# Graph attention with residual, then a top-2 routed SiLU expert feed-forward

A Trainium2 kernel in raw Bass, and a series of changes to it. Each change is traced through the code, then its result is given.

The kernel first runs a software pipeline over the G graphs: `run_steps` gives PE, ACT, DVE and Pool the same steps t, and each step works on several graphs at different stages of normalisation, attention, residual and routing. The two banks of `misc_bank` swap the roles m0 and m1 every step, and routing is done for groups of four graphs (QUAD), from logits through top-2 choice and ranks to slots and gates. Pool then scatters each token's row into the DRAM tensor `slots`, while ACT and DVE split the expert weights into a high and a low part. A second pipeline, around `run_tiles`, loads tiles of 128 rows, applies the expert whose weight columns are read from a table, and scatters the scaled results, which are finally added to the residual. The engines are ordered by counting semaphores, each wait naming the count it needs.

## The inputs

The reference program's inputs, by name, type and shape:

~~~text
x: float32 [64, 128, 128]
adj: float32 [64, 128, 128]
L0_gnn_Wq: float32 [128, 128]
L0_gnn_bq: float32 [128]
L0_gnn_Wk: float32 [128, 128]
L0_gnn_bk: float32 [128]
L0_gnn_Wv: float32 [128, 128]
L0_gnn_bv: float32 [128]
L0_gnn_Wo: float32 [128, 128]
L0_gnn_bo: float32 [128]
L0_ffn_gate_w: float32 [128, 16]
L0_ffn_gate_b: float32 [16]
L0_ffn_w1: float32 [16, 128, 256]
L0_ffn_w2: float32 [16, 128, 256]
L0_ffn_w3: float32 [16, 256, 128]
~~~

## The kernel

This version passes the check below. Parts that the changes do not touch are left out, as marked.

~~~python
from contextlib import ExitStack
import concourse.bass as bass
from concourse import mybir
F32 = mybir.dt.float32
F32R = mybir.dt.float32r
BF16 = mybir.dt.bfloat16
I32 = mybir.dt.int32
U32 = mybir.dt.uint32
ALU = mybir.AluOpType
ACT = mybir.ActivationFunctionType
AX = mybir.AxisListType
P = 128
EPS = 1e-5
NEG = -9000000000000000.0
QUAD = 4
def static(v):
    return isinstance(v, int)
def wait(eng, sem, count):
    if not static(count) or count > 0:
        eng.wait_ge(sem, count)
def graph_attention_moe(nc, x, adj, wq, bq, wk, bk, wv, bv, wo, bo, gate_w, gate_b, w1, w2, w3, out):
    G, N, D = x.shape
    E, _, HID = w1.shape
    HEADS = 8
    HD = D // HEADS
    assert N == P and D == P and HID == 2 * P and HD == 16 and G % QUAD == 0
    QSCALE = float(HD) ** -0.5
    TOKENS = G * N
    TOPK = 2
    REGION = TOKENS + P
    ROW = D + 2
    NT_MAX = TOPK * TOKENS // P + E - 1
    RING = 16
    NT = -(-NT_MAX // RING) * RING
    FILL_ROW = E * REGION
    UP, DOWN = 2 * HID, 2 * D
    CHUNK = 4
    PAIRS = 8
    LAG = 4
    TILE_LOOP = RING + LAG
    NCHUNK = G // CHUNK
    X_FIRST = min(3 * CHUNK, G)
    STATS, APPLY, XT, QKV = 5, 4, 3, 2
    T_FIRST = -STATS
    T_LOOP = 14
    T_LOOP_END = T_LOOP + (G - STATS - T_LOOP) // QUAD * QUAD
    T_LAST = G - QUAD + 13
    assert T_LOOP_END > T_LOOP
    PIECE = E * UP // 64
    SPLIT_FIRST = X_FIRST - 2
    SPLIT_STEPS = T_LOOP_END - SPLIT_FIRST + (E * UP - (T_LOOP_END - SPLIT_FIRST) * PIECE) // (2 * PIECE)
    assert E * UP == G * N and UP == 2 * DOWN and SPLIT_FIRST < T_LOOP and SPLIT_FIRST + SPLIT_STEPS < T_LAST
    assert (T_LOOP_END - SPLIT_FIRST) % 2 == 0
    xs = nc.dram_tensor("slots", (E * REGION + P, ROW), F32, kind="Internal").ap()
    ys = nc.dram_tensor("expert_rows", (TOPK * TOKENS, D), F32, kind="Internal").ap()
    with ExitStack() as ctx:
        def sb(name, shape, dt=F32):
            return ctx.enter_context(nc.sbuf_tensor(name, shape, dt))
        def sem(name):
            return ctx.enter_context(nc.semaphore(name))
        bank = [ctx.enter_context(nc.psum_tensor(f"bank{i}", [P, 512], F32)) for i in range(8)]
        score_bank, pt_bank, misc_bank = bank[0:4], bank[4:6], bank[6:8]
        with ExitStack() as first_use:
            adj_all = first_use.enter_context(nc.sbuf_tensor("adj_all", [P, G * N], F32))
            w12_sb = first_use.enter_context(nc.sbuf_tensor("w12_sb", [P, E * UP], F32))
# ... lines 66 to 139 left out
        def wait_apart(eng, semaphore, count):
            if static(count) and count <= 0:
                return
            eng.wait_ge(semaphore, count)
            eng.sem_inc(s["apart"], 1)
        def cols(tensor, g, width=D):
            return tensor[:, g * width:(g + 1) * width] if static(g) else tensor[:, bass.ds(g * width, width)]
        def kept_at(g):
            return x2n_kept[:, g % 16, :] if static(g) else x2n_kept[:, bass.ds(g % 16, 1), :].squeeze(1)
        def live(g):
            return not static(g) or 0 <= g < G
        def upto(count, most=G):
            return min(count, most) if static(count) else count
        def run_steps(eng, step):
            for t in range(T_FIRST, T_LOOP):
                step(t, t % QUAD)
            with eng.Fori(T_LOOP, T_LOOP_END - QUAD + 1, QUAD) as t:
                for k in range(QUAD):
                    step(t + k, (T_LOOP + k) % QUAD)
            for t in range(T_LOOP_END, T_LAST + 1):
                step(t, t % QUAD)
        def run_tiles(eng, tile_step):
            first, last = -2, NT + 3
            start = TILE_LOOP
            end = start + (NT - 2 - start) // RING * RING
            for t in range(first, start):
                tile_step(t, t % RING)
            with eng.Fori(start, end - RING + 1, RING) as t:
                for k in range(RING):
                    tile_step(t + k, (start + k) % RING)
            for t in range(end, last):
                tile_step(t, t % RING)
        def piece_of(t):
            i = t - SPLIT_FIRST
            if not static(i):
                return bass.ds(i * PIECE, PIECE)
            late = max(t - T_LOOP_END, 0)
            first = (i + late) * PIECE
            return slice(first, first + (2 if t >= T_LOOP_END else 1) * PIECE) if 0 <= i < SPLIT_STEPS else None
        SCATTER_STEPS = {3: (11, (0,)), 0: (12, (1,)), 1: (13, (2, 3)), 2: (0, ())}
        def quad_of(t, offset):
            if static(t):
                q = (t - offset) // QUAD
                return q if 0 <= q < G // QUAD else None
            return t
        def quad_count(t, offset, each=1):
            if static(t):
                return each * ((t - offset) // QUAD + 1)
            return (t - (offset - QUAD)) * each // QUAD if each % QUAD else (t - (offset - QUAD)) * (each // QUAD)
        block = ctx.enter_context(nc.Block())
        @block.sync
        def _(sp):
            x_v = x.rearrange("g n d -> n g d")
            adj_v = adj.rearrange("g n m -> n g m")
            xa = x_all[:, :].rearrange("p (g d) -> p g d", d=D)
            aa = adj_all[:, :].rearrange("p (g d) -> p g d", d=N)
            sp.dma_start(xa[:, 0:X_FIRST, :], x_v[:, 0:X_FIRST, :]).then_inc(s["x_first_loaded"], 16)
            for dst, src in ((wq_sb, wq), (wk_sb, wk), (wv_sb, wv), (wo_sb, wo), (gw_sb, gate_w)):
                sp.dma_start(dst[:, :], src).then_inc(s["small_loaded"], 16)
            for j, src in ((0, bq), (1, bk), (2, bv)):
                sp.dma_start(bqkv[:, j:j + 1], src.rearrange("(p a) -> p a", a=1)).then_inc(s["small_loaded"], 16)
            for dst, src in ((bo_bc, bo), (gb_bc, gate_b)):
                sp.dma_start(dst[:, :], src.rearrange("(a d) -> a d", a=1).to_broadcast([P, dst.shape[1]])
                             ).then_inc(s["small_loaded"], 16)
            sp.dma_start(aa[:, 0:X_FIRST, :], adj_v[:, 0:X_FIRST, :]).then_inc(s["adj_first_loaded"], 16)
            sp.dma_start(xa[:, X_FIRST:G, :], x_v[:, X_FIRST:G, :]).then_inc(s["x_rest_loaded"], 16)
            sp.dma_start(aa[:, X_FIRST:G, :], adj_v[:, X_FIRST:G, :]).then_inc(s["adj_rest_loaded"], 16)
            w12_v = w12_sb[:, :].rearrange("p (e n) -> p e n", e=E)
            sp.dma_start(w12_v[:, :, 0:HID], w1.rearrange("e d h -> d e h")).then_inc(s["experts_loaded"], 16)
            sp.dma_start(w12_v[:, :, HID:UP], w2.rearrange("e d h -> d e h")).then_inc(s["experts_loaded"], 16)
            w3_v = w3_sb[:, :].rearrange("p (e n) -> p e n", e=E)
            for c in range(2):
                sp.dma_start(w3_v[:, :, c * D:(c + 1) * D],
                             w3[:, c * P:(c + 1) * P, :].rearrange("e p o -> p e o")).then_inc(s["experts_loaded"], 16)
            sp.wait_ge(s["const_made"], 1)
            sp.dma_start(xs[FILL_ROW:FILL_ROW + P, :], fill[:, :]).then_inc(s["regions_filled"], 16)
            sp.wait_ge(s["free_i_done"], 1)
            behind = [sp.alloc_register(f"behind{e}") for e in range(E)]
            sp.load(behind, next_free_i[0:1, 0:E])
            for e in range(E):
                first = sp.snap(behind[e], min_val=e * REGION, max_val=e * REGION + TOKENS)
                sp.dma_start(xs[bass.ds(first, P), :], fill[:, :]).then_inc(s["regions_filled"], 16)
            for u in range(QUAD):
                sp.wait_ge(scattered[u], 16 * TOPK * (G // QUAD))
            sp.wait_ge(s["regions_filled"], 16 * (E + 1))
            sp.wait_ge(s["table_done"], 2)
            def load_tile(t, u, first_lap):
                if not first_lap:
                    wait_apart(sp, tile_scattered[u], t - u)
                row = sp.value_load(row_at[0:1, bass.ds(t, 1)], min_val=0, max_val=FILL_ROW)
                sp.dma_start(tile_in[:, u, :], xs[bass.ds(row, P), :]).then_inc(tile_loaded[u], 16)
            for t in range(RING):
                load_tile(t, t, True)
            with sp.Fori(RING, NT - RING + 1, RING) as t:
                for k in range(RING):
                    load_tile(t + k, k, False)
            for u in range(RING):
                sp.wait_ge(tile_scattered[u], 16 * (NT // RING))
            ys_v = ys[0:TOPK * TOKENS, :].rearrange("(c g p k) d -> c p g (k d)", g=CHUNK, p=P, k=TOPK)
            out_v = out.rearrange("(c g) n d -> c n g d", g=CHUNK)
            for c in range(min(PAIRS, NCHUNK)):
                sp.dma_start(pair_rows[:, c % PAIRS], ys_v[c]).then_inc(pair_loaded[c % PAIRS], 16)
            for c in range(NCHUNK):
                sp.wait_ge(s["out_done"], c + 1)
                if c + PAIRS < NCHUNK:
                    sp.dma_start(pair_rows[:, c % PAIRS], ys_v[c + PAIRS]).then_inc(pair_loaded[c % PAIRS], 16)
                sp.dma_start(out_v[c], xa[:, c * CHUNK:(c + 1) * CHUNK, :]).then_inc(s["sum_done"], 16)
            sp.wait_ge(s["sum_done"], 16 * NCHUNK)
        @block.gpsimd
        def _(pool):
# ... lines 250 to 276 left out
            g_.affine_select(out=head_of[:, :], in_=head_of[:, :], compare_op=ALU.is_ge, fill=0.0, base=0,
                             pattern=[[-HD, HEADS]], channel_multiplier=1).then_inc(s["const_zeroed"], 1)
            pool.wait_ge(s["const_zeroed"], 2)
            g_.affine_select(out=head_of[:, :], in_=head_of[:, :], compare_op=ALU.is_ge, fill=0.0, base=HD - 1,
                             pattern=[[HD, HEADS]], channel_multiplier=-1).then_inc(s["const_made"], 1)
            pool.wait_ge(s["bias_done"], 1)
            def step(t, k):
                if live(t + STATS) or live(t - 2):
                    b = (k + 1) % 2
                    if live(t + STATS):
                        wait_apart(pool, s["mv1_done"], t + STATS + 1)
                    if live(t - 2):
                        wait_apart(pool, s["mv2_done"], t - 1)
                    g_.tensor_scalar(var_eps[:, b, :], mean_var[:, b, :, 1], EPS, None, ALU.add
                                     ).then_inc(s["eps_done"], 1)
                    wait_apart(pool, s["eps_done"], t - T_FIRST + 1)
                    g_.tensor_tensor(rstd[:, b, :], var_eps[:, b, :], neg_half[:, :], ALU.pow
                                     ).then_inc(s["rstd_done"], 1)
                g = t + XT
                if live(g):
                    pool.wait_ge(s["xn_done"], g + 1)
                    g_.tensor_tensor(cols(x_all, g), cols(x_all, g), bo_bc[:, :], ALU.add).then_inc(s["x_bo_done"], 1)
                offset, us = SCATTER_STEPS[k]
                if k in (3, 1) and quad_of(t, offset) is not None:
                    q, half = quad_count(t, offset), slice(0, 2) if k == 3 else slice(2, 4)
                    made = (t - 9) // 2
                    if k == 3:
                        pool.wait_ge(s["gates_done"], q)
                        pool.wait_ge(s["slot_done"], q)
                        wait_apart(pool, s["dest_done"], quad_count(t, offset + QUAD))
                    for u in range(half.start, half.stop):
                        wait_apart(pool, scattered[u], quad_count(t, offset + QUAD, 16 * TOPK))
                    g_.tensor_copy(rows[:, half, :, D], gates[:, half, :])
                    g_.tensor_copy(rows[:, half, :, D + 1].bitcast(I32), dest[:, half, :])
                    g_.tensor_copy(slot_out[:, half, :], slot[:, half, :]).then_inc(s["rows_made"], 1)
                    wait_apart(pool, s["rows_made"], made)
                    if k == 1:
                        g_.tensor_scalar(dest[:, :, :], dest[:, :, :], float(QUAD * P * TOPK), None, ALU.add
                                         ).then_inc(s["dest_done"], 1)
                if us and quad_of(t, offset) is not None:
                    for u in us:
                        g = t - offset + u if static(t) else t + (u - offset)
                        wait_apart(pool, s["row_data"], g + 1)
                        for c in range(TOPK):
                            g_.indirect_dma_start(
                                out=xs, out_offset=bass.IndirectOffsetOnAxis(ap=slot_out[:, u, c:c + 1], axis=0),
                                in_=rows[:, u, c, :], in_offset=None,
                                bounds_check=FILL_ROW - 1, oob_is_err=False).then_inc(scattered[u], 16)
            run_steps(pool, step)
            def scatter_tile(t, u):
                wait_apart(pool, s["tile_out_done"], t + 1)
                g_.indirect_dma_start(
                    out=ys, out_offset=bass.IndirectOffsetOnAxis(ap=tile_in[:, u, D + 1:D + 2].bitcast(I32), axis=0),
                    in_=tile_out[:, u, :], in_offset=None,
                    bounds_check=TOPK * TOKENS - 1, oob_is_err=False).then_inc(tile_scattered[u], 16)
            with pool.Fori(0, NT - RING + 1, RING) as t:
                for u in range(RING):
                    scatter_tile(t + u, u)
        @block.vector
        def _(dve):
            v = nc.vector
            dve.wait_ge(s["const_made"], 1)
            v.memset(q_pairs[:, :, :, :], 0.0)
            v.tensor_reduce(parity[:, :], head_of[:, :].rearrange("p (j a) -> p a j", a=2), AX.X, ALU.add
# ... lines 341 to 348 left out
            dve.wait_ge(s["bias_psum"], 1)
            v.tensor_tensor(bo_bc[:, :], misc_bank[0][:, 0:D], bo_bc[:, :], ALU.add).then_inc(s["bias_done"], 1)
            dve.wait_ge(s["x_first_loaded"], 16)
            def mark_absent(first, last):
                v.tensor_scalar(no_edge[:, first * N:last * N], adj_all[:, first * N:last * N], 0.0, None, ALU.is_le
                                ).then_inc(s["mask_done"], 1)
            def route_top2(t, k):
                wait_apart(dve, s["logit_done"], t - 3)
                v.max(top_val[:, k, :], logits[:, k, :]).then_inc(s["top_val_done"], 1)
                wait_apart(dve, s["top_val_done"], t - 3)
                v.max_index(top_idx[:, k, :], top_val[:, k, :], logits[:, k, :]).then_inc(s["top_idx_done"], 1)
                if k == 3:
                    if quad_of(t, 11) is not None:
                        dve.wait_ge(s["gap_exp_done"], quad_count(t, 11))
                    v.tensor_tensor(gap[:, :], top_val[:, :, 1], top_val[:, :, 0], ALU.subtract
                                    ).then_inc(s["gap_done"], 1)
            def route_onehot(t):
                dve.wait_ge(s["top_idx_done"], t - 4)
                v.tensor_copy(top_f[:, :].rearrange("p (u c) -> p u c", c=TOPK), top_idx[:, :, 0:TOPK]
                              ).then_inc(s["top_f_done"], 1)
                dve.wait_ge(s["top_f_done"], quad_count(t, 8))
                v.tensor_tensor(onehot[:, :, :, :].rearrange("p u c e -> p (u c) e"),
                                expert_iota[:, :].unsqueeze(1).to_broadcast([P, QUAD * TOPK, E]),
                                top_f[:, :].unsqueeze(2).to_broadcast([P, QUAD * TOPK, E]), ALU.is_equal
                                ).then_inc(s["onehot_done"], 1)
                dve.wait_ge(s["onehot_done"], quad_count(t, 8))
                v.tensor_tensor(chosen[:, :, :], onehot[:, :, 0, :], onehot[:, :, 1, :], ALU.add
                                ).then_inc(s["chosen_done"], 1)
            def route_places(t, misc):
                q = quad_count(t, 10)
                rank = misc[:, 256:256 + (QUAD + 1) * E].rearrange("p (u e) -> p u e", e=E)
                dve.wait_ge(s["rank_psum"], q)
                wait(dve, s["free_done"], quad_count(t, 10 + QUAD))
                v.tensor_tensor(place[:, :, :], rank[:, 0:QUAD, :],
                                next_free[:, :].unsqueeze(1).to_broadcast([P, QUAD, E]), ALU.add
                                ).then_inc(s["place_done"], 1)
                dve.wait_ge(s["place_done"], q)
                v.tensor_tensor(next_free[:, :], rank[:, QUAD, :], next_free[:, :], ALU.add).then_inc(s["free_done"], 1)
            def route_slots(t):
                q = quad_count(t, 10)
                for c in range(TOPK):
                    hot = v.tensor_tensor(place_hot[:, :, c, :], onehot[:, :, c, :], place[:, :, :], ALU.mult)
                hot.then_inc(s["place_hot_done"], 1)
                dve.wait_ge(s["place_hot_done"], q)
                wait(dve, s["rows_made"], quad_count(t, 10 + QUAD, 2))
                with nc.allow_low_precision(reason="whole numbers below 2^24, exact in float32 and int32"):
                    v.tensor_reduce(slot[:, :, :].rearrange("p u c -> p (u c)"),
                                    place_hot[:, :, :, :].rearrange("p u c e -> p (u c) e"), AX.X, ALU.add
                                    ).then_inc(s["slot_done"], 1)
            def route_gates(t):
                q = quad_count(t, 9)
                wait(dve, s["rows_made"], quad_count(t, 9 + QUAD, 2))
                dve.wait_ge(s["gap_exp_done"], q)
                v.tensor_scalar(gap_den[:, :], gap_exp[:, :], 1.0, None, ALU.add).then_inc(s["gap_den_done"], 1)
                dve.wait_ge(s["gap_den_done"], q)
                v.reciprocal(gates[:, :, 0], gap_den[:, :]).then_inc(s["gate1_done"], 1)
                dve.wait_ge(s["gate1_done"], q)
                v.tensor_tensor(gates[:, :, 1], gates[:, :, 0], gap_exp[:, :], ALU.mult).then_inc(s["gates_done"], 1)
            def split_lo(t):
                piece = piece_of(t)
                dve.wait_ge(s["w12_hi_done"], t - SPLIT_FIRST + 1)
                v.tensor_tensor(w12_lo[:, piece], w12_sb[:, piece], w12_hi[:, piece].bitcast(F32), ALU.subtract
                                ).then_inc(s["w12_lo_done"], 1)
            def step(t, k):
                m0, m1 = misc_bank[k % 2], misc_bank[(k + 1) % 2]
# ... lines 414 to 421 left out
                def row_max(h):
                    dve.wait_ge(s["score_psum"], 2 * t + h + 1)
                    v.tensor_reduce(neg_max[:, k % 2, 4 * h:4 * h + 4],
                                    score_bank[2 * (k % 2) + h][:, :].rearrange("p (a n) -> p a n", a=4),
                                    AX.X, ALU.max, negate=True).then_inc(s["max_done"], 1)
# ... lines 427 to 443 left out
                if live(g):
# ... lines 445 to 447 left out
                    v.tensor_scalar(xn[:, b, :], cols(x_all, g), mean_var[:, b, 0, 0:1], rstd[:, b, 0:1],
                                    ALU.subtract, ALU.mult).then_inc(s["xn_done"], 1)
                g = t - 2
                if live(g):
                    dve.wait_ge(s["wo_psum"], g + 1)
                    dve.wait_ge(s["x_bo_done"], g + 1)
                    v.tensor_tensor(cols(x_all, g), m0[:, 0:D], cols(x_all, g), ALU.add).then_inc(s["x2_done"], 1)
                g = t + STATS
                if live(g):
                    b = (k + STATS) % 2
                    v.bn_stats(stats[:, 0, :], cols(x_all, g)).then_inc(s["stats1_done"], 1)
                if live(t - 2):
                    wait_apart(dve, s["x2_done"], t - 1)
                    v.bn_stats(stats[:, 1, :], cols(x_all, t - 2)).then_inc(s["stats2_done"], 1)
                if live(g):
# ... lines 463 to 467 left out
                    v.bn_aggr(mean_var[:, (k + 1) % 2, 1, :], stats[:, 1, :]).then_inc(s["mv2_done"], 1)
                if live(t):
                    row_max(1)
                g = t - 4
                if live(g):
                    dve.wait_ge(s["logit_psum"], g + 1)
                    wait(dve, s["x2T_psum"], upto(t - 2))
                    if k == 2 and quad_of(t, 10) is not None:
                        dve.wait_ge(s["rank_psum"], quad_count(t, 10))
                    v.tensor_tensor(logits[:, k, :], m1[:, P:P + E], gb_bc[:, :], ALU.add).then_inc(s["logit_done"], 1)
                g = t - 3
                if live(g):
                    dve.wait_ge(s["x2T_psum"], g + 1)
                    v.tensor_copy(x2T[:, :], m1[:, 0:P]).then_inc(s["x2T_done"], 1)
                if k == 2 and quad_of(t, 10) is not None:
                    route_places(t, m1)
                g = t - 1
                if live(g):
                    o_ps = m0[:, 0:HEADS * (HD + 1)].rearrange("p (h d) -> p h d", h=HEADS)
                    dve.wait_ge(s["pv_psum"], 2 * g + 2)
                    v.reciprocal(recip_sum[:, :], o_ps[:, :, HD]).then_inc(s["recip_done"], 1)
                    dve.wait_ge(s["recip_done"], g + 1)
                    wait(dve, s["oT_psum"], g)
# ... lines 491 to 494 left out
                if live(g):
# ... lines 496 to 499 left out
                    v.tensor_scalar(x2n[:, (k + 2) % 4, :], cols(x_all, g), mean_var[:, b, 1, 0:1], rstd[:, b, 1:2],
                                    ALU.subtract, ALU.mult).then_inc(s["x2n_done"], 1)
                if piece_of(t - 1) is not None:
                    split_lo(t - 1)
                if k == 0 and quad_of(t, 8) is not None:
                    route_onehot(t)
                if live(t - 4):
                    route_top2(t, k)
                if k == 1 and quad_of(t, 9) is not None:
                    route_gates(t)
                if k == 2 and quad_of(t, 10) is not None:
                    route_slots(t)
            run_steps(dve, step)
            dve.wait_ge(s["free_done"], G // QUAD)
            v.tensor_copy(next_free_i[:, :], next_free[:, :]).then_inc(s["free_i_done"], 1)
            v.tensor_tensor(counts[:, :], next_free[:, :], region_base[:, :], ALU.subtract).then_inc(s["counts_done"], 1)
            dve.wait_ge(s["counts_psum"], 1)
            v.tensor_scalar(ntiles_a[:, :], misc_bank[0][0:E, 0:1], float(P - 1), None, ALU.add).then_inc(s["nt_a"], 1)
            dve.wait_ge(s["nt_a"], 1)
            v.tensor_scalar(ntiles_i[:, :], ntiles_a[:, :], P.bit_length() - 1, None, ALU.arith_shift_right
# ... lines 520 to 531 left out
            v.tensor_scalar(expert_f[:, :], misc_bank[0][0:1, 0:NT], float(E - 1), None, ALU.min)
            v.tensor_tensor(row_f[:, :], misc_bank[1][0:1, 0:NT], tile_row0[:, :], ALU.add).then_inc(s["table_f"], 1)
            dve.wait_ge(s["table_f"], 1)
            v.tensor_scalar(w_at[:, :], expert_f[:, :], float(DOWN), None, ALU.mult).then_inc(s["table_done"], 1)
            v.tensor_scalar(row_at[:, :], row_f[:, :], float(FILL_ROW), None, ALU.min).then_inc(s["table_done"], 1)
            def tile_step(t, k):
                g = t + 1
                if not static(g) or 0 <= g < NT:
                    b = (k + 1) % 2
                    dve.wait_ge(s["tile_T_hi_done"], g + 1)
                    wait(dve, s["gemm1_psum"], g - 1)
                    v.tensor_tensor(tile_T_lo[:, b, :], bank[6 + b][:, 0:P], tile_T_hi[:, b, :].bitcast(F32),
                                    ALU.subtract).then_inc(s["tile_T_lo_done"], 1)
                if not static(t) or 0 <= t < NT:
                    b = k % 2
                    dve.wait_ge(s["silu_done"], t + 1)
                    wait(dve, s["hT_psum"], t - 1)
                    v.tensor_tensor(hidden[:, b, :], silu[:, b, :], bank[b][:, HID:2 * HID], ALU.mult
                                    ).then_inc(s["hidden_done"], 1)
                g = t - 1
                if not static(g) or 0 <= g < NT:
                    b = (k + 1) % 2
                    dve.wait_ge(s["hT_psum"], g + 1)
                    wait(dve, s["gemm2_psum"], g - 1)
                    v.tensor_copy(hiddenT[:, b, :], bank[2 + b][:, 0:HID]).then_inc(s["hT_done"], 1)
# ... lines 557 to 565 left out
        def _(act):
            a = nc.scalar
            act.wait_ge(s["const_dve"], 1)
            def step(t, k):
                m0, m1 = misc_bank[k % 2], misc_bank[(k + 1) % 2]
                def exps(h):
                    act.wait_ge(s["max_done"], 2 * t + h + 1)
                    wait(act, s["pt_psum"], 2 * (t - 2) + h + 1)
                    for i in range(4):
                        head = 4 * h + i
                        ex = a.activation(probs[:, k % 2, head, :], score_bank[2 * (k % 2) + h][:, i * P:(i + 1) * P],
                                          ACT.Exp, bias=neg_max[:, k % 2, head:head + 1])
                    ex.then_inc(s["exp_done"], 1)
                g = t - 2
                if live(g):
                    act.wait_ge(s["oT_psum"], g + 1)
                    a.copy(o_T[:, :], m1[:, 0:P]).then_inc(s["oT_done"], 1)
                if live(t):
                    exps(0)
                g = t - 1
                if live(g):
                    act.wait_ge(s["pt_psum"], 2 * g + 2)
                    wait(act, s["pv_psum"], 2 * (g - 1) + 2)
                    a.copy(probsT[:, 4:8, :], pt_bank[1][:, :].rearrange("p (h n) -> p h n", h=4)
                           ).then_inc(s["pt1_done"], 1)
                g = t + XT
                if live(g):
                    act.wait_ge(s["xT_psum"], g + 1)
                    wait(act, s["qkv_psum"], g - 1)
                    a.copy(xnT[:, (k + XT) % 2, :], m1[:, 0:P]).then_inc(s["xnT_done"], 1)
                if live(t):
                    exps(1)
                g = t - 3
                if live(g):
                    act.wait_ge(s["x2n_done"], g + 1)
                    a.copy(kept_at(g), x2n[:, (k + 1) % 4, :]).then_inc(s["x2n_kept"], 1)
                offset, us = SCATTER_STEPS[k]
                if us and quad_of(t, offset) is not None:
                    for u in us:
                        g = t - offset + u if static(t) else t + (u - offset)
                        act.wait_ge(s["x2n_kept"], g + 1)
                        if not static(g) or g >= QUAD:
                            act.wait_ge(scattered[u], quad_count(t, offset + QUAD, 16 * TOPK))
                        a.copy(rows[:, u, :, 0:D], kept_at(g).unsqueeze(1).to_broadcast([P, TOPK, D])
                               ).then_inc(s["row_data"], 1)
                if k == 1 and quad_of(t, 9) is not None:
                    q = quad_count(t, 9)
                    act.wait_ge(s["gap_done"], q)
                    wait(act, s["gates_done"], quad_count(t, 9 + QUAD))
                    a.activation(gap_exp[:, :], gap[:, :], ACT.Exp).then_inc(s["gap_exp_done"], 1)
                piece = piece_of(t)
                if piece is not None:
                    if static(t) and t == SPLIT_FIRST:
                        act.wait_ge(s["experts_loaded"], 16 * 4)
                        act.wait_ge(s["mask_done"], 2)
                    a.copy(w12_hi[:, piece], w12_sb[:, piece]).then_inc(s["w12_hi_done"], 1)
                g = t + QKV
# ... lines 623 to 634 left out
            def tile_step(t, k):
                g = t + 1
                if not static(g) or 0 <= g < NT:
                    b = (k + 1) % 2
                    act.wait_ge(s["tile_T_psum"], g + 1)
                    wait(act, s["gemm1_psum"], g - 1)
                    a.copy(tile_T_hi[:, b, :], bank[6 + b][:, 0:P]).then_inc(s["tile_T_hi_done"], 1)
                if not static(t) or 0 <= t < NT:
                    b = k % 2
                    act.wait_ge(s["gemm1_psum"], t + 1)
                    wait(act, s["hidden_done"], t - 1)
                    a.activation(silu[:, b, :], bank[b][:, 0:HID], ACT.Silu).then_inc(s["silu_done"], 1)
                g = t - 3
                if not static(g) or 0 <= g < NT:
                    u = (k - 3) % RING
                    act.wait_ge(s["gemm2_psum"], g + 1)
                    if not static(g) or g >= RING:
                        act.wait_ge(tile_scattered[u], g - u)
                    a.activation(tile_out[:, u, :], bank[4 + (k + 1) % 2][:, 0:D], ACT.Copy,
                                 scale=tile_in[:, u, D:D + 1]).then_inc(s["tile_out_done"], 1)
            act.wait_ge(s["gates_done"], G // QUAD)
            a.activation(gap_exp[:, :], gap[:, :], ACT.Silu)
            run_tiles(act, tile_step)
        @block.tensor
        def _(pe):
            mm, tr = nc.tensor.matmul, nc.tensor.transpose
            pe.wait_ge(s["const_dve"], 1)
            mm(misc_bank[0][:, 0:D], bv_cols[:, :], wo_sb[:, :], start=True, stop=True).then_inc(s["bias_psum"], 1)
            pe.wait_ge(s["bias_done"], 1)
            def step(t, k):
                m0, m1 = misc_bank[k % 2], misc_bank[(k + 1) % 2]
                def scores(h):
                    wait(pe, s["exp_done"], 2 * (t - 2) + h + 1)
                    at = score_bank[2 * (k % 2) + h]
                    mm(at[:, :].rearrange("p (a n) -> p a n", a=4), neg_ident[:, :],
                       cols(no_edge, t).unsqueeze(1).to_broadcast([P, 4, P]), start=True, stop=False)
                    for j in range(2):
                        last = mm(at[:, 2 * j * P:2 * (j + 1) * P], q_pairs[:, k % 2, 2 * h + j, :],
                                  k_parity[:, k % 2, :, :].rearrange("p a n -> p (a n)"), start=False, stop=(j == 1))
                    last.then_inc(s["score_psum"], 1)
                def transpose_probs(h):
                    g = t - 1
                    pe.wait_ge(s["exp_done"], 2 * g + h + 1)
                    wait(pe, s["pt1_done" if h else "pt0_done"], g)
                    for i in range(4):
                        last = tr(pt_bank[h][:, i * P:(i + 1) * P], probs[:, (k + 1) % 2, 4 * h + i, :], ident[:, :])
                    last.then_inc(s["pt_psum"], 1)
                def weigh_values(h):
                    g = t - 1
                    pe.wait_ge(s["pt1_done" if h else "pt0_done"], g + 1)
                    for head in range(4 * h, 4 * h + 4):
                        last = mm(m0[:, head * (HD + 1):(head + 1) * (HD + 1)], probsT[:, head, :],
                                  v_aug[:, (k + 3) % 4, head, :], start=True, stop=True)
                    last.then_inc(s["pv_psum"], 1)
# ... lines 689 to 699 left out
                if live(g):
                    pe.wait_ge(s["oT_done"], g + 1)
                    pe.wait_ge(s["qkv_done"], upto(t + 2))
                    if static(t):
                        wait(pe, s["x2T_done"], upto(t - 3))
                        wait(pe, s["logit_done"], upto(t - 4))
                        wait(pe, s["free_done"], upto((t - 11) // QUAD + 1, G // QUAD))
                    mm(m0[:, 0:D], o_T[:, :], wo_sb[:, :], start=True, stop=True).then_inc(s["wo_psum"], 1)
                if live(t - 1):
                    transpose_probs(1)
                g = t + XT
                if live(g):
                    pe.wait_ge(s["xn_done"], g + 1)
                    wait(pe, s["oT_done"], t - 1)
                    if static(t):
                        wait(pe, s["qkv_done"], t + 1)
                    tr(m1[:, 0:P], xn[:, (k + XT) % 2, :], ident[:, :]).then_inc(s["xT_psum"], 1)
                if live(t):
                    scores(1)
                if live(t - 1):
                    wait(pe, s["x2_done"], t - 1)
                    pe.wait_ge(s["qkv_done"], upto(t + 2))
                    weigh_values(0)
                if live(t - 4) or live(t - 3) or (k == 2 and quad_of(t, 10) is not None):
                    pe.wait_ge(s["xnT_done"], upto(t + XT + 1))
                    if static(t):
                        wait(pe, s["oT_done"], upto(t - 1))
                        wait(pe, s["x2_done"], upto(t - 2))
                        wait(pe, s["logit_done"], upto(t - 5))
                        wait(pe, s["x2T_done"], upto(t - 4))
                if live(t - 4):
                    pe.wait_ge(s["x2T_done"], t - 3)
                    mm(m1[:, P:P + E], x2T[:, :], gw_sb[:, :], start=True, stop=True).then_inc(s["logit_psum"], 1)
                if k == 2 and quad_of(t, 10) is not None:
                    pe.wait_ge(s["chosen_done"], quad_count(t, 10))
                    for u in range(QUAD + 1):
                        at = m1[:, 256 + u * E:256 + (u + 1) * E]
                        if u < QUAD:
                            last = mm(at, before_bf[:, :], chosen[:, u, :], start=True, stop=(u == 0))
                        for w in range(u):
                            last = mm(at, ones_bf[:, :], chosen[:, w, :], start=(u == QUAD and w == 0), stop=(w == u - 1))
                    last.then_inc(s["rank_psum"], 1)
                g = t - 3
                if live(g):
                    pe.wait_ge(s["x2n_done"], g + 1)
                    tr(m1[:, 0:P], x2n[:, (k + 1) % 4, :], ident[:, :]).then_inc(s["x2T_psum"], 1)
                if live(t - 1):
                    weigh_values(1)
                g = t + QKV
                if live(g):
                    b = (k + QKV) % 2
                    pe.wait_ge(s["xnT_done"], upto(g + 2))
                    wait(pe, s["x2T_done"], t - 2)
                    wait(pe, s["logit_done"], t - 3)
                    if k == 2 and quad_of(t, 10) is not None:
                        pe.wait_ge(s["free_done"], quad_count(t, 10))
                    mm(m1[:, 0:P], wq_sb[:, :], xnT[:, b, :], start=True, stop=True)
                    mm(m1[:, P:2 * P], wk_sb[:, :], xnT[:, b, :], start=True, stop=True)
                    mm(m1[:, 2 * P:3 * P], xnT[:, b, :], wv_sb[:, :], start=True, stop=True).then_inc(s["qkv_psum"], 1)
            run_steps(pe, step)
            pe.wait_ge(s["counts_done"], 1)
            mm(misc_bank[0][0:E, 0:1], counts[0:1, :], one[0:1, :], start=True, stop=True).then_inc(s["counts_psum"], 1)
            pe.wait_ge(s["nt_f"], 1)
            mm(misc_bank[1][0:E, 0:1], upto16[:, :], ntiles[:, :], start=True, stop=True).then_inc(s["upto_psum"], 1)
            pe.wait_ge(s["passed_done"], 1)
            pe.wait_ge(s["jump_done"], 1)
            mm(misc_bank[0][0:1, 0:NT], one[0:E, :], passed[:, :], start=True, stop=True)
            mm(misc_bank[1][0:1, 0:NT], jump[:, :], passed[:, :], start=True, stop=True).then_inc(s["table_psum"], 1)
            pe.wait_ge(s["table_done"], 2)
            pe.wait_ge(s["experts_loaded"], 16 * 4)
            column_regs = [pe.alloc_register(f"columns{i}") for i in range(LAG + RING)]
            def load_columns(t):
                count = min(LAG + RING, NT - (t - LAG)) if static(t) else LAG + RING
                at = slice(t - LAG, t - LAG + count) if static(t) else bass.ds(t - LAG, count)
                pe.load(column_regs[0:count], w_at[0:1, at])
            def columns(i):
                return pe.snap(column_regs[i], min_val=0, max_val=(E - 1) * DOWN)
            def due(g):
                return not static(g) or 0 <= g < NT
            pe.wait_ge(s["w12_lo_done"], SPLIT_STEPS)
            def tile_step(t, k):
                i = (k - TILE_LOOP) % RING + LAG
                if static(t) and t < TILE_LOOP:
                    i = t
                    if t == 0:
                        load_columns(LAG)
                elif i == LAG:
                    load_columns(t)
                if due(t):
                    b = k % 2
                    col = columns(i)
                    pe.wait_ge(s["tile_T_hi_done"], t + 1)
                    wait(pe, s["hidden_done"], t - 1)
                    mm(bank[b][:, :], tile_T_hi[:, b, :], w12_hi[:, bass.ds(2 * col, UP)],
                       start=True, stop=False)
                    mm(bank[b][:, :], tile_T_hi[:, b, :], w12_lo[:, bass.ds(2 * col, UP)],
                       start=False, stop=False)
                    pe.wait_ge(s["tile_T_lo_done"], t + 1)
                    mm(bank[b][:, :], tile_T_lo[:, b, :], w12_hi[:, bass.ds(2 * col, UP)],
                       start=False, stop=True).then_inc(s["gemm1_psum"], 1)
                g = t - 3
                if due(g):
                    b, col = (k + 1) % 2, columns(i - 3)
                    pe.wait_ge(s["hT_done"], g + 1)
                    wait(pe, s["tile_out_done"], g - 1)
                    for c in range(2):
                        last = mm(bank[4 + b][:, 0:D], hiddenT[:, b, c * P:(c + 1) * P],
                                  w3_sb[:, bass.ds(col + c * D, D)], start=(c == 0), stop=(c == 1))
                    last.then_inc(s["gemm2_psum"], 1)
                g = t + 2
                if due(g):
                    b, u = k % 2, (k + 2) % RING
                    pe.wait_ge(tile_loaded[u], g + (RING - u))
                    wait(pe, s["tile_T_lo_done"], g - 1)
                    tr(bank[6 + b][:, 0:P], tile_in[:, u, 0:D], ident[:, :]).then_inc(s["tile_T_psum"], 1)
                g = t - 1
                if due(g):
                    b = (k + 1) % 2
                    pe.wait_ge(s["hidden_done"], g + 1)
                    wait(pe, s["hT_done"], g - 1)
                    for c in range(2):
                        last = tr(bank[2 + b][:, c * P:(c + 1) * P], hidden[:, b, c * P:(c + 1) * P], ident[:, :])
                    last.then_inc(s["hT_psum"], 1)
            run_tiles(pe, tile_step)
_INS = ["x", "adj", "L0_gnn_Wq", "L0_gnn_bq", "L0_gnn_Wk", "L0_gnn_bk", "L0_gnn_Wv", "L0_gnn_bv", "L0_gnn_Wo",
        "L0_gnn_bo", "L0_ffn_gate_w", "L0_ffn_gate_b", "L0_ffn_w1", "L0_ffn_w2", "L0_ffn_w3"]
def kernel(**inputs):
# ... lines 827 to 831 left out
    for name in _INS:
        a = np.ascontiguousarray(inputs[name])
        arrays[f"in_{name}"] = a
        args.append(nc.dram_tensor(f"in_{name}", a.shape, mybir.dt.from_np(a.dtype), kind="ExternalInput").ap())
    out = nc.dram_tensor("out", arrays["in_x"].shape, F32, kind="ExternalOutput").ap()
# ... lines 837 to 840 left out
~~~

## The check

Each version is built for the chip and then run in the instruction-level simulator with its race detector on. The run must end, and the outputs must be finite and agree with the reference within bounds. A version can fail by a data race (a PSUM bank conflict among them), a semaphore race, a deadlock, NaN or inf, wrong values, a read of memory that it has not written, or a refusal by the build. The simulator fills memory that was never written with NaN and refuses most reads of bytes that still belong to an earlier tile.

## Change 1, to the kernel above

~~~diff
--- before.py
+++ after.py
@@ -42,9 +42,9 @@
     X_FIRST = min(3 * CHUNK, G)
     STATS, APPLY, XT, QKV = 5, 4, 3, 2
     T_FIRST = -STATS
-    T_LOOP = 14
+    T_LOOP = 18
     T_LOOP_END = T_LOOP + (G - STATS - T_LOOP) // QUAD * QUAD
-    T_LAST = G - QUAD + 13
+    T_LAST = G - QUAD + 14
     assert T_LOOP_END > T_LOOP
     PIECE = E * UP // 64
     SPLIT_FIRST = X_FIRST - 2
@@ -176,7 +176,7 @@
             late = max(t - T_LOOP_END, 0)
             first = (i + late) * PIECE
             return slice(first, first + (2 if t >= T_LOOP_END else 1) * PIECE) if 0 <= i < SPLIT_STEPS else None
-        SCATTER_STEPS = {3: (11, (0,)), 0: (12, (1,)), 1: (13, (2, 3)), 2: (0, ())}
+        SCATTER_STEPS = {3: (11, (0,)), 0: (12, (1,)), 1: (13, (2,)), 2: (14, (3,))}
         def quad_of(t, offset):
             if static(t):
                 q = (t - offset) // QUAD
@@ -313,7 +313,7 @@
                     if k == 1:
                         g_.tensor_scalar(dest[:, :, :], dest[:, :, :], float(QUAD * P * TOPK), None, ALU.add
                                          ).then_inc(s["dest_done"], 1)
-                if us and quad_of(t, offset) is not None:
+                if quad_of(t, offset) is not None:
                     for u in us:
                         g = t - offset + u if static(t) else t + (u - offset)
                         wait_apart(pool, s["row_data"], g + 1)
@@ -472,19 +472,18 @@
                 if live(g):
                     dve.wait_ge(s["logit_psum"], g + 1)
                     wait(dve, s["x2T_psum"], upto(t - 2))
-                    if k == 2 and quad_of(t, 10) is not None:
-                        dve.wait_ge(s["rank_psum"], quad_count(t, 10))
                     v.tensor_tensor(logits[:, k, :], m1[:, P:P + E], gb_bc[:, :], ALU.add).then_inc(s["logit_done"], 1)
                 g = t - 3
                 if live(g):
                     dve.wait_ge(s["x2T_psum"], g + 1)
                     v.tensor_copy(x2T[:, :], m1[:, 0:P]).then_inc(s["x2T_done"], 1)
+                if live(t - 1):
+                    dve.wait_ge(s["pv_psum"], 2 * t)
                 if k == 2 and quad_of(t, 10) is not None:
-                    route_places(t, m1)
+                    route_places(t, m0)
                 g = t - 1
                 if live(g):
                     o_ps = m0[:, 0:HEADS * (HD + 1)].rearrange("p (h d) -> p h d", h=HEADS)
-                    dve.wait_ge(s["pv_psum"], 2 * g + 2)
                     v.reciprocal(recip_sum[:, :], o_ps[:, :, HD]).then_inc(s["recip_done"], 1)
                     dve.wait_ge(s["recip_done"], g + 1)
                     wait(dve, s["oT_psum"], g)
@@ -600,7 +599,7 @@
                     act.wait_ge(s["x2n_done"], g + 1)
                     a.copy(kept_at(g), x2n[:, (k + 1) % 4, :]).then_inc(s["x2n_kept"], 1)
                 offset, us = SCATTER_STEPS[k]
-                if us and quad_of(t, offset) is not None:
+                if quad_of(t, offset) is not None:
                     for u in us:
                         g = t - offset + u if static(t) else t + (u - offset)
                         act.wait_ge(s["x2n_kept"], g + 1)
@@ -720,25 +719,30 @@
                     wait(pe, s["x2_done"], t - 1)
                     pe.wait_ge(s["qkv_done"], upto(t + 2))
                     weigh_values(0)
-                if live(t - 4) or live(t - 3) or (k == 2 and quad_of(t, 10) is not None):
+                if k == 2 and quad_of(t, 10) is not None:
+                    pe.wait_ge(s["chosen_done"], quad_count(t, 10))
+                    pe.wait_ge(s["x2_done"], upto(t - 1))
+                    if static(t):
+                        pe.wait_ge(s["logit_done"], upto(t - 4))
+                        pe.wait_ge(s["x2T_done"], upto(t - 3))
+                    for u in range(QUAD + 1):
+                        at = m0[:, 256 + u * E:256 + (u + 1) * E]
+                        if u < QUAD:
+                            last = mm(at, before_bf[:, :], chosen[:, u, :], start=True, stop=(u == 0))
+                        for w in range(u):
+                            last = mm(at, ones_bf[:, :], chosen[:, w, :], start=(u == QUAD and w == 0), stop=(w == u - 1))
+                    last.then_inc(s["rank_psum"], 1)
+                if live(t - 4) or live(t - 3):
                     pe.wait_ge(s["xnT_done"], upto(t + XT + 1))
                     if static(t):
                         wait(pe, s["oT_done"], upto(t - 1))
                         wait(pe, s["x2_done"], upto(t - 2))
                         wait(pe, s["logit_done"], upto(t - 5))
                         wait(pe, s["x2T_done"], upto(t - 4))
+                        wait(pe, s["free_done"], upto((t - 11) // QUAD + 1, G // QUAD))
                 if live(t - 4):
                     pe.wait_ge(s["x2T_done"], t - 3)
                     mm(m1[:, P:P + E], x2T[:, :], gw_sb[:, :], start=True, stop=True).then_inc(s["logit_psum"], 1)
-                if k == 2 and quad_of(t, 10) is not None:
-                    pe.wait_ge(s["chosen_done"], quad_count(t, 10))
-                    for u in range(QUAD + 1):
-                        at = m1[:, 256 + u * E:256 + (u + 1) * E]
-                        if u < QUAD:
-                            last = mm(at, before_bf[:, :], chosen[:, u, :], start=True, stop=(u == 0))
-                        for w in range(u):
-                            last = mm(at, ones_bf[:, :], chosen[:, w, :], start=(u == QUAD and w == 0), stop=(w == u - 1))
-                    last.then_inc(s["rank_psum"], 1)
                 g = t - 3
                 if live(g):
                     pe.wait_ge(s["x2n_done"], g + 1)
@@ -751,8 +755,6 @@
                     pe.wait_ge(s["xnT_done"], upto(g + 2))
                     wait(pe, s["x2T_done"], t - 2)
                     wait(pe, s["logit_done"], t - 3)
-                    if k == 2 and quad_of(t, 10) is not None:
-                        pe.wait_ge(s["free_done"], quad_count(t, 10))
                     mm(m1[:, 0:P], wq_sb[:, :], xnT[:, b, :], start=True, stop=True)
                     mm(m1[:, P:2 * P], wk_sb[:, :], xnT[:, b, :], start=True, stop=True)
                     mm(m1[:, 2 * P:3 * P], xnT[:, b, :], wv_sb[:, :], start=True, stop=True).then_inc(s["qkv_psum"], 1)
~~~

The rank matmuls move from m1 to m0 ahead of the logit matmul, route_places follows, the fourth graph's scatter gets its own step, and T_LOOP and T_LAST grow. Two things are to be checked: whether PE and DVE accesses to the bank holding the ranks stay ordered in every step, and whether each scatter finds its rows and slot_out entries complete and not yet replaced.

At k == 2, m0 is `misc_bank[0]`. With attention live, the wo block and step t - 1's qkv block have waited out step t - 1's reads of it, and the ranks wait on `x2_done` at t - 1. DVE returns only past `pv_psum` at 2t, raised by weigh_values(1), behind the ranks on PE. Step t + 1's printed writes there follow `oT_done` for graph t - 1, whose tile DVE computes after route_places. When drained, the ranks at G + 2 wait `logit_done` at G - 2 and `x2T_done` at G - 1. Step G + 3's logit write waits `free_done` at (G + 3 - 11) // 4 + 1 = G/4 - 1, that same group. The bank stays ordered.

Quad q fills its halves at 4q + 11 and 4q + 13 and scatters at 4q + 11 to 4q + 14. Graph 4q + 3 follows `rows_made` at 2q + 2 and `row_data` at 4q + 4. Refills at 4q + 17 (Pool) and 4q + 18 (ACT) wait `scattered[3]` at 32(q + 1). Its `x2n_kept` slot is rewritten at 4q + 22. T_LAST = G + 10 holds the last scatter.

Verdict: it passes the check.

Result: the version passed the check.

## Change 2, on top of change 1

~~~diff
--- before.py
+++ after.py
@@ -722,9 +722,6 @@
                 if k == 2 and quad_of(t, 10) is not None:
                     pe.wait_ge(s["chosen_done"], quad_count(t, 10))
                     pe.wait_ge(s["x2_done"], upto(t - 1))
-                    if static(t):
-                        pe.wait_ge(s["logit_done"], upto(t - 4))
-                        pe.wait_ge(s["x2T_done"], upto(t - 3))
                     for u in range(QUAD + 1):
                         at = m0[:, 256 + u * E:256 + (u + 1) * E]
                         if u < QUAD:
~~~

Before the rank matmuls, PE no longer waits in static steps on logit_done and x2T_done; the waits on chosen_done and x2_done stay. Two things are to be checked: whether DVE's earlier reads of logits and x2T from that bank precede the rank matmuls in steps with live attention work, and whether they also precede the last rank group, after attention has drained.

With attention live, the wo matmul into m0 precedes the ranks. In static steps it waits on `x2T_done` at t - 3 and `logit_done` at t - 4, which are step t - 1's reads of that bank. In the loop, step t - 1's qkv block has waited for the same counts. Those steps hold.

The last group runs at G + 6. Its `chosen_done` comes from route_onehot in step G + 4, behind `top_idx_done` at G, hence after step G + 3's logits read. It holds too.

The group before it, at G + 2, is also drained: graph t - 2 = G does not exist, so no wo block runs. Its `chosen_done` comes from step G, and `x2_done` reaches G at DVE's add early in step G + 1. Later in step G + 1, where k is 1 and m1 is `misc_bank[0]`, DVE reads logits of graph G - 3 there, once `x2T_psum` reaches G - 1. That transpose is PE's last work of the step, so PE may go straight to the ranks. Write and read meet in one bank, which the Trainium skill's PSUM page forbids.

Verdict: it fails with a data race.

Result: the version failed with a data race.

~~~text
PsumBankConflict: PSUM bank conflict (core 0): DVE READ(bank6) and the earlier PE WRITE(bank6) both use PSUM bank 6, partitions 0-31, and nothing orders them: the earlier instruction is PE instruction #2128 and engine DVE is only synchronized with PE instructions through #2114. Two engines may not access one 2048-byte PSUM bank within the same 32-partition quadrant at the same time, reads included and whether or not their bytes overlap (here partitions 0-127 on PE and 0-127 on DVE): the bank is one single-ported RAM per partition and the hardware does not arbitrate. On trn2 the NEFF runs to completion and NRT reports TRAINIUM_NC_ERROR_TYPE_PSUM_COLLISION (NRT_EXEC_COMPLETED_WITH_ERR, code 1004), a colliding read can return corrupted data and a colliding Activation or DVE write is mostly dropped; measured for every pairing of a PE write, an Activation read or write and a DVE read or write in one block, clean across quadrants and across banks. Order the two with a semaphore wait, or put them on different banks. (neuron-cc's scheduler fences such pairs, in a pass concourse does not run; Tile serializes the accesses to each PSUM bank.)
[cut]
~~~

## Change 3, to the kernel above

~~~diff
--- before.py
+++ after.py
@@ -297,31 +297,26 @@
                     pool.wait_ge(s["xn_done"], g + 1)
                     g_.tensor_tensor(cols(x_all, g), cols(x_all, g), bo_bc[:, :], ALU.add).then_inc(s["x_bo_done"], 1)
                 offset, us = SCATTER_STEPS[k]
-                if k in (3, 1) and quad_of(t, offset) is not None:
-                    q, half = quad_count(t, offset), slice(0, 2) if k == 3 else slice(2, 4)
-                    made = (t - 9) // 2
+                if us and quad_of(t, offset) is not None:
                     if k == 3:
-                        pool.wait_ge(s["gates_done"], q)
-                        pool.wait_ge(s["slot_done"], q)
-                        wait_apart(pool, s["dest_done"], quad_count(t, offset + QUAD))
-                    for u in range(half.start, half.stop):
+                        pool.wait_ge(s["gates_done"], quad_count(t, offset))
+                        pool.wait_ge(s["slot_done"], quad_count(t, offset))
+                    for u in us:
                         wait_apart(pool, scattered[u], quad_count(t, offset + QUAD, 16 * TOPK))
-                    g_.tensor_copy(rows[:, half, :, D], gates[:, half, :])
-                    g_.tensor_copy(rows[:, half, :, D + 1].bitcast(I32), dest[:, half, :])
-                    g_.tensor_copy(slot_out[:, half, :], slot[:, half, :]).then_inc(s["rows_made"], 1)
-                    wait_apart(pool, s["rows_made"], made)
-                    if k == 1:
-                        g_.tensor_scalar(dest[:, :, :], dest[:, :, :], float(QUAD * P * TOPK), None, ALU.add
+                        g = t - offset + u if static(t) else t + (u - offset)
+                        g_.tensor_copy(rows[:, u, :, D], gates[:, u, :])
+                        g_.tensor_copy(rows[:, u, :, D + 1].bitcast(I32), dest[:, u, :])
+                        g_.tensor_copy(slot_out[:, u, :], slot[:, u, :]).then_inc(s["rows_made"], 1)
+                        wait_apart(pool, s["rows_made"], g + 1)
+                        g_.tensor_scalar(dest[:, u, :], dest[:, u, :], float(QUAD * P * TOPK), None, ALU.add
                                          ).then_inc(s["dest_done"], 1)
-                if us and quad_of(t, offset) is not None:
-                    for u in us:
-                        g = t - offset + u if static(t) else t + (u - offset)
                         wait_apart(pool, s["row_data"], g + 1)
                         for c in range(TOPK):
                             g_.indirect_dma_start(
                                 out=xs, out_offset=bass.IndirectOffsetOnAxis(ap=slot_out[:, u, c:c + 1], axis=0),
                                 in_=rows[:, u, c, :], in_offset=None,
                                 bounds_check=FILL_ROW - 1, oob_is_err=False).then_inc(scattered[u], 16)
+                        wait_apart(pool, s["dest_done"], g + 1)
             run_steps(pool, step)
             def scatter_tile(t, u):
                 wait_apart(pool, s["tile_out_done"], t + 1)
~~~

Pool now fills rows and slot_out and advances dest one graph at a time, beside that graph's scatter, instead of filling by halves of a quad and advancing dest once per quad. Two things are to be checked: whether each dest column is advanced only after its copy and before its next read, and whether the rows_made counts awaited in route_gates and route_slots cover every Pool read of gates and slot they overwrite.

Pool copies `dest[:, u, :]` into rows, and the `slot_out` copy that follows raises `rows_made` once per graph: u = 0 at t = 4q + 11, u = 1 at 4q + 12, u = 2 and 3 at 4q + 13. `wait_apart(pool, s["rows_made"], g + 1)` stands before the add to that column, and `dest_done` at g + 1 is awaited a quad ahead of the next copy. Dest holds.

`rows_made` now rises by four per quad, while route_gates awaits `quad_count(t, 9 + QUAD, 2)`. At t = 13 that is 2 * ((13 - 13) // 4 + 1) = 2, reached in Pool's step 12 after graph 1. The copies of `gates[:, 2, :]` and `gates[:, 3, :]` belong to Pool's step 13, which itself waits on `mv2_done` from DVE's step 13, raised ahead of route_gates.

DVE therefore issues `v.reciprocal(gates[:, :, 0], gap_den[:, :])` over all four graphs with no order against Pool's read of graph 2's gates. route_slots has the same shortfall for `slot`, awaiting 2 at t = 14, but it comes a step later.

Verdict: it fails with a data race.

Result: the version failed with a data race.

~~~text
RaceCondition: Single-core race (core 0)
WRITE(gates) without proper synchronization with prior op READ(gates) which is Pool instruction #95, but this WRITE is only synchronized with Pool instructions through #93.
Prior Instruction I-1073 :  PL TensorCopy out=[dt.float32@rows_set+648:[[1040, 128], [130, 2]]] in=[dt.float32@gates_set+4:[[8, 128], [1, 2]]] 
Current Instruction I-2436 : DVE Reciprocal wait:S[gap_den_done]>=2 out=[dt.float32@gates_set:[[8, 128], [2, 4]]] in=[dt.float32@gap_den_set:[[4, 128], [1, 4]]]  update:S[gate1_done]++1
~~~

## Change 4, to the kernel above

~~~diff
--- before.py
+++ after.py
@@ -46,11 +46,10 @@
     T_LOOP_END = T_LOOP + (G - STATS - T_LOOP) // QUAD * QUAD
     T_LAST = G - QUAD + 13
     assert T_LOOP_END > T_LOOP
-    PIECE = E * UP // 64
-    SPLIT_FIRST = X_FIRST - 2
-    SPLIT_STEPS = T_LOOP_END - SPLIT_FIRST + (E * UP - (T_LOOP_END - SPLIT_FIRST) * PIECE) // (2 * PIECE)
-    assert E * UP == G * N and UP == 2 * DOWN and SPLIT_FIRST < T_LOOP and SPLIT_FIRST + SPLIT_STEPS < T_LAST
-    assert (T_LOOP_END - SPLIT_FIRST) % 2 == 0
+    PIECE = 128
+    PIECES = E * UP // PIECE
+    SPLIT_FIRST = T_LAST + 1 - PIECES
+    assert E * UP == G * N and UP == 2 * DOWN and X_FIRST - 2 <= SPLIT_FIRST < T_LOOP and T_LOOP_END <= T_LAST
     xs = nc.dram_tensor("slots", (E * REGION + P, ROW), F32, kind="Internal").ap()
     ys = nc.dram_tensor("expert_rows", (TOPK * TOKENS, D), F32, kind="Internal").ap()
     with ExitStack() as ctx:
@@ -171,11 +170,9 @@
                 tile_step(t, t % RING)
         def piece_of(t):
             i = t - SPLIT_FIRST
-            if not static(i):
-                return bass.ds(i * PIECE, PIECE)
-            late = max(t - T_LOOP_END, 0)
-            first = (i + late) * PIECE
-            return slice(first, first + (2 if t >= T_LOOP_END else 1) * PIECE) if 0 <= i < SPLIT_STEPS else None
+            if static(i):
+                return slice(i * PIECE, (i + 1) * PIECE) if i >= 0 else None
+            return bass.ds(i * PIECE, PIECE)
         SCATTER_STEPS = {3: (11, (0,)), 0: (12, (1,)), 1: (13, (2, 3)), 2: (0, ())}
         def quad_of(t, offset):
             if static(t):
@@ -211,14 +208,11 @@
             for c in range(2):
                 sp.dma_start(w3_v[:, :, c * D:(c + 1) * D],
                              w3[:, c * P:(c + 1) * P, :].rearrange("e p o -> p e o")).then_inc(s["experts_loaded"], 16)
-            sp.wait_ge(s["const_made"], 1)
+            sp.wait_ge(s["free_i_done"], 1)
+            for e in range(E):
+                first = sp.value_load(next_free_i[0:1, e:e + 1], min_val=e * REGION, max_val=e * REGION + TOKENS)
+                sp.dma_start(xs[bass.ds(first, P), :], fill[:, :]).then_inc(s["regions_filled"], 16)
             sp.dma_start(xs[FILL_ROW:FILL_ROW + P, :], fill[:, :]).then_inc(s["regions_filled"], 16)
-            sp.wait_ge(s["free_i_done"], 1)
-            behind = [sp.alloc_register(f"behind{e}") for e in range(E)]
-            sp.load(behind, next_free_i[0:1, 0:E])
-            for e in range(E):
-                first = sp.snap(behind[e], min_val=e * REGION, max_val=e * REGION + TOKENS)
-                sp.dma_start(xs[bass.ds(first, P), :], fill[:, :]).then_inc(s["regions_filled"], 16)
             for u in range(QUAD):
                 sp.wait_ge(scattered[u], 16 * TOPK * (G // QUAD))
             sp.wait_ge(s["regions_filled"], 16 * (E + 1))
@@ -297,31 +291,26 @@
                     pool.wait_ge(s["xn_done"], g + 1)
                     g_.tensor_tensor(cols(x_all, g), cols(x_all, g), bo_bc[:, :], ALU.add).then_inc(s["x_bo_done"], 1)
                 offset, us = SCATTER_STEPS[k]
-                if k in (3, 1) and quad_of(t, offset) is not None:
-                    q, half = quad_count(t, offset), slice(0, 2) if k == 3 else slice(2, 4)
-                    made = (t - 9) // 2
+                if us and quad_of(t, offset) is not None:
                     if k == 3:
-                        pool.wait_ge(s["gates_done"], q)
-                        pool.wait_ge(s["slot_done"], q)
-                        wait_apart(pool, s["dest_done"], quad_count(t, offset + QUAD))
-                    for u in range(half.start, half.stop):
+                        pool.wait_ge(s["gates_done"], quad_count(t, offset))
+                        pool.wait_ge(s["slot_done"], quad_count(t, offset))
+                    for u in us:
                         wait_apart(pool, scattered[u], quad_count(t, offset + QUAD, 16 * TOPK))
-                    g_.tensor_copy(rows[:, half, :, D], gates[:, half, :])
-                    g_.tensor_copy(rows[:, half, :, D + 1].bitcast(I32), dest[:, half, :])
-                    g_.tensor_copy(slot_out[:, half, :], slot[:, half, :]).then_inc(s["rows_made"], 1)
-                    wait_apart(pool, s["rows_made"], made)
-                    if k == 1:
-                        g_.tensor_scalar(dest[:, :, :], dest[:, :, :], float(QUAD * P * TOPK), None, ALU.add
+                        g = t - offset + u if static(t) else t + (u - offset)
+                        g_.tensor_copy(rows[:, u, :, D], gates[:, u, :])
+                        g_.tensor_copy(rows[:, u, :, D + 1].bitcast(I32), dest[:, u, :])
+                        g_.tensor_copy(slot_out[:, u, :], slot[:, u, :]).then_inc(s["rows_made"], 1)
+                        wait_apart(pool, s["rows_made"], g + 1)
+                        g_.tensor_scalar(dest[:, u, :], dest[:, u, :], float(QUAD * P * TOPK), None, ALU.add
                                          ).then_inc(s["dest_done"], 1)
-                if us and quad_of(t, offset) is not None:
-                    for u in us:
-                        g = t - offset + u if static(t) else t + (u - offset)
                         wait_apart(pool, s["row_data"], g + 1)
                         for c in range(TOPK):
                             g_.indirect_dma_start(
                                 out=xs, out_offset=bass.IndirectOffsetOnAxis(ap=slot_out[:, u, c:c + 1], axis=0),
                                 in_=rows[:, u, c, :], in_offset=None,
                                 bounds_check=FILL_ROW - 1, oob_is_err=False).then_inc(scattered[u], 16)
+                        wait_apart(pool, s["dest_done"], g + 1)
             run_steps(pool, step)
             def scatter_tile(t, u):
                 wait_apart(pool, s["tile_out_done"], t + 1)
@@ -652,8 +641,6 @@
                         act.wait_ge(tile_scattered[u], g - u)
                     a.activation(tile_out[:, u, :], bank[4 + (k + 1) % 2][:, 0:D], ACT.Copy,
                                  scale=tile_in[:, u, D:D + 1]).then_inc(s["tile_out_done"], 1)
-            act.wait_ge(s["gates_done"], G // QUAD)
-            a.activation(gap_exp[:, :], gap[:, :], ACT.Silu)
             run_tiles(act, tile_step)
         @block.tensor
         def _(pe):
@@ -776,7 +763,7 @@
                 return pe.snap(column_regs[i], min_val=0, max_val=(E - 1) * DOWN)
             def due(g):
                 return not static(g) or 0 <= g < NT
-            pe.wait_ge(s["w12_lo_done"], SPLIT_STEPS)
+            pe.wait_ge(s["w12_lo_done"], PIECES)
             def tile_step(t, k):
                 i = (k - TILE_LOOP) % RING + LAG
                 if static(t) and t < TILE_LOOP:
~~~

The expert-weight split takes one 128-column piece per step up to T_LAST, Pool builds rows per graph, SP's fills are reordered, and the early Silu goes. Two things are to be checked: whether split_lo, one step behind ACT, raises w12_lo_done to PIECES within run_steps, and whether the rows_made counts DVE awaits cover every Pool read of gates and slot.

The assert gives E * UP = 128 G, so PIECES = G, T_LAST = G + 9 and SPLIT_FIRST = 10. ACT splits piece t - 10, through piece G - 1 at T_LAST. DVE calls `split_lo(t - 1)`, so its step T_LAST handles piece G - 2, and `run_steps` raises `w12_lo_done` to PIECES - 1, one short of what PE awaits. That is a fault, but PE comes to this wait only after `run_steps`, long after step 13.

Pool now raises `rows_made` once per graph: for the first quad at steps 11 and 12, then twice in step 13. route_gates still awaits `quad_count(t, 9 + QUAD, 2)`, which at t = 13 is 2 * (0 + 1) = 2. Graphs 0 and 1 satisfy it. The copies of `gates[:, 2, :]` and `gates[:, 3, :]` are only then due, in Pool's step 13.

DVE's `v.reciprocal(gates[:, :, 0], gap_den[:, :])` overwrites the first gate of every graph in the quad, and nothing puts Pool's read of graph 2's gates before it. route_slots awaits 2 as well, for `slot`, one step later, so gates is met first.

Verdict: it fails with a data race.

Result: the version failed with a data race.

~~~text
RaceCondition: Single-core race (core 0)
WRITE(gates) without proper synchronization with prior op READ(gates) which is Pool instruction #95, but this WRITE is only synchronized with Pool instructions through #93.
Prior Instruction I-1183 :  PL TensorCopy out=[dt.float32@rows_set+648:[[1040, 128], [130, 2]]] in=[dt.float32@gates_set+4:[[8, 128], [1, 2]]] 
Current Instruction I-2546 : DVE Reciprocal wait:S[gap_den_done]>=2 out=[dt.float32@gates_set:[[8, 128], [2, 4]]] in=[dt.float32@gap_den_set:[[4, 128], [1, 4]]]  update:S[gate1_done]++1
~~~
